# Layer-0 MLP stage: rescheduling of the biased residual copy (x2b) and of the x1 and h2 loads across the steps of a block

A Trainium2 kernel in raw Bass, reviewed for correctness before it was run.

## The reference

~~~python
import numpy as np
import jax
import jax.numpy as jnp
def _softmax(x, axis=-1):
    return jax.nn.softmax(x, axis=axis)
def _gelu(x):
    return jax.nn.gelu(x, approximate=True)
def _silu(x):
    return jax.nn.silu(x)
def _sigmoid(x):
    return jax.nn.sigmoid(x)
def _layernorm(x, axis=-1, eps=1e-05):
    m = jnp.mean(x, axis=axis, keepdims=True)
    v = jnp.var(x, axis=axis, keepdims=True)
    return (x - m) / jnp.sqrt(v + eps)
def _scatter_add(tgt, idx, src, axis=0):
    return tgt.at[idx].add(src)
def _segment_sum(src, seg, n):
    return jax.ops.segment_sum(src, seg, n)
kernel_name = 'mk_cond_seq_d2_seqx_r2_7925ff'
def setup_inputs(seed: int=0):
    np.random.seed(seed)
    _w = jnp.asarray
    def _rec_inputs():
        import jax
        import jax.numpy as jnp
        _rk = jax.random.key(seed)
        x = -0.0002928 + 1 * jax.random.normal(jax.random.fold_in(_rk, 1), (4, 1024, 512), jnp.float32)
        _lenS = 1024 - jax.random.randint(jax.random.fold_in(_rk, 7), (4,), 0, max(1, 1024 // 4) + 1, jnp.int32)
        _lenS2 = 1024 - jax.random.randint(jax.random.fold_in(_rk, 8), (4,), 0, max(1, 1024 // 4) + 1, jnp.int32)
        cond_1024 = 0.00786388 + 1.0143 * jax.random.normal(jax.random.fold_in(_rk, 11), (4, 512), jnp.float32)
        _validS = jnp.arange(1024)[None, :] < _lenS[:, None]
        _validS2 = jnp.arange(1024)[None, :] < _lenS2[:, None]
        _causal = jnp.tril(jnp.ones((1024, 1024), dtype=bool))
        mask_BxS_bf1 = jnp.ones((4, 1024), dtype=bool)
        return (x, cond_1024, mask_BxS_bf1)
    x, cond_1024, mask_BxS_bf1 = _rec_inputs()
    def _L0_cond_setup():
        import jax, jax.numpy as jnp
        import numpy as np
        EPS = 1e-05
        NEG_INF = -1e+30
        def layer_norm(x, g, b):
            mu = jnp.mean(x, axis=-1, keepdims=True)
            var = jnp.var(x, axis=-1, keepdims=True)
            return (x - mu) * jax.lax.rsqrt(var + EPS) * g + b
        B, L, D, H, F = (2, 1024, 512, 16, 2048)
        key = jax.random.key(seed)
        ks = jax.random.split(key, 12)
        s = 0.02
        return {'x': jax.random.normal(ks[0], (B, L, D), jnp.float32), 'torus_dist': jax.random.uniform(ks[1], (1, L, L), jnp.float32), 'time_emb': jax.random.normal(ks[2], (B, D), jnp.float32), 'mask': jnp.ones((B, L), dtype=bool), 'ln1_g': jnp.ones((D,), jnp.float32), 'ln1_b': jnp.zeros((D,), jnp.float32), 'Wqkv': jax.random.normal(ks[3], (D, 3 * D), jnp.float32) * s, 'Wout': jax.random.normal(ks[4], (D, D), jnp.float32) * s, 'torus_scale': jnp.full((H,), 0.1, jnp.float32), 'ln2_g': jnp.ones((D,), jnp.float32), 'ln2_b': jnp.zeros((D,), jnp.float32), 'W1': jax.random.normal(ks[5], (D, F), jnp.float32) * s, 'b1': jnp.zeros((F,), jnp.float32), 'W2': jax.random.normal(ks[6], (F, D), jnp.float32) * s, 'b2': jnp.zeros((D,), jnp.float32), 'Wt': jax.random.normal(ks[7], (D, 2 * D), jnp.float32) * s, 'bt': jnp.zeros((2 * D,), jnp.float32)}
    _L0_cond_all = _L0_cond_setup()
    _L0_cond_in = {k: v for k, v in _L0_cond_all.items() if k in ('torus_dist', 'ln1_g', 'ln1_b', 'Wqkv', 'Wout', 'torus_scale', 'ln2_g', 'ln2_b', 'W1', 'b1', 'W2', 'b2', 'Wt', 'bt')}
    del _L0_cond_all
    def _L1_cond_setup():
        import jax, jax.numpy as jnp
        import numpy as np
        from jax import lax
        EPS = 1e-05
        RMS_EPS = 1e-06
        def act_quant(x):
            s = 127.0 / jnp.clip(jnp.max(jnp.abs(x), axis=-1, keepdims=True), EPS)
            xq = jnp.clip(jnp.round(x * s), -128, 127) / s
            return x + lax.stop_gradient(xq - x)
        def weight_quant(w):
            s = 1.0 / jnp.clip(jnp.mean(jnp.abs(w)), EPS)
            wq = jnp.clip(jnp.round(w * s), -1, 1) / s
            return w + lax.stop_gradient(wq - w)
        def bitlinear(x, w, b):
            return act_quant(x) @ weight_quant(w).T + b
        def rmsnorm(x, g):
            return x * lax.rsqrt(jnp.mean(x * x, axis=-1, keepdims=True) + RMS_EPS) * g
        def adaln(x, c, g, w, b):
            emb = bitlinear(c[:, None, :], w, b)
            scale, shift = jnp.split(emb, 2, axis=-1)
            return rmsnorm(x, g) * (1 + scale) + shift
        key = jax.random.key(seed)
        ks = jax.random.split(key, 16)
        B, T, D, H, FF, CD = (2, 1024, 512, 16, 2048, 512)
        p = lambda k, shp: jax.random.normal(k, shp, jnp.float32) * 0.02
        return {'x': jax.random.normal(ks[0], (B, T, D), jnp.float32), 'c': jax.random.normal(ks[1], (B, CD), jnp.float32), 'g1': jnp.ones((D,), jnp.float32), 'w_ada1': p(ks[2], (2 * D, CD)), 'b_ada1': jnp.zeros((2 * D,), jnp.float32), 'w_qkv': p(ks[3], (3 * D, D)), 'b_qkv': jnp.zeros((3 * D,), jnp.float32), 'w_proj': p(ks[4], (D, D)), 'b_proj': jnp.zeros((D,), jnp.float32), 'g2': jnp.ones((D,), jnp.float32), 'w_ada2': p(ks[5], (2 * D, CD)), 'b_ada2': jnp.zeros((2 * D,), jnp.float32), 'w_fc1': p(ks[6], (FF, D)), 'b_fc1': jnp.zeros((FF,), jnp.float32), 'w_fc2': p(ks[7], (D, FF)), 'b_fc2': jnp.zeros((D,), jnp.float32)}
    _L1_cond_all = _L1_cond_setup()
    _L1_cond_in = {k: v for k, v in _L1_cond_all.items() if k in ('g1', 'w_ada1', 'b_ada1', 'w_qkv', 'b_qkv', 'w_proj', 'b_proj', 'g2', 'w_ada2', 'b_ada2', 'w_fc1', 'b_fc1', 'w_fc2', 'b_fc2')}
    del _L1_cond_all
    return {'x': x, 'cond_1024': cond_1024, 'mask_BxS_bf1': mask_BxS_bf1, 'L0_cond_torus_dist': _L0_cond_in['torus_dist'], 'L0_cond_ln1_g': _L0_cond_in['ln1_g'], 'L0_cond_ln1_b': _L0_cond_in['ln1_b'], 'L0_cond_Wqkv': _L0_cond_in['Wqkv'], 'L0_cond_Wout': _L0_cond_in['Wout'], 'L0_cond_torus_scale': _L0_cond_in['torus_scale'], 'L0_cond_ln2_g': _L0_cond_in['ln2_g'], 'L0_cond_ln2_b': _L0_cond_in['ln2_b'], 'L0_cond_W1': _L0_cond_in['W1'], 'L0_cond_b1': _L0_cond_in['b1'], 'L0_cond_W2': _L0_cond_in['W2'], 'L0_cond_b2': _L0_cond_in['b2'], 'L0_cond_Wt': _L0_cond_in['Wt'], 'L0_cond_bt': _L0_cond_in['bt'], 'L1_cond_g1': _L1_cond_in['g1'], 'L1_cond_w_ada1': _L1_cond_in['w_ada1'], 'L1_cond_b_ada1': _L1_cond_in['b_ada1'], 'L1_cond_w_qkv': _L1_cond_in['w_qkv'], 'L1_cond_b_qkv': _L1_cond_in['b_qkv'], 'L1_cond_w_proj': _L1_cond_in['w_proj'], 'L1_cond_b_proj': _L1_cond_in['b_proj'], 'L1_cond_g2': _L1_cond_in['g2'], 'L1_cond_w_ada2': _L1_cond_in['w_ada2'], 'L1_cond_b_ada2': _L1_cond_in['b_ada2'], 'L1_cond_w_fc1': _L1_cond_in['w_fc1'], 'L1_cond_b_fc1': _L1_cond_in['b_fc1'], 'L1_cond_w_fc2': _L1_cond_in['w_fc2'], 'L1_cond_b_fc2': _L1_cond_in['b_fc2']}
def reference(x, cond_1024, mask_BxS_bf1, L0_cond_torus_dist, L0_cond_ln1_g, L0_cond_ln1_b, L0_cond_Wqkv, L0_cond_Wout, L0_cond_torus_scale, L0_cond_ln2_g, L0_cond_ln2_b, L0_cond_W1, L0_cond_b1, L0_cond_W2, L0_cond_b2, L0_cond_Wt, L0_cond_bt, L1_cond_g1, L1_cond_w_ada1, L1_cond_b_ada1, L1_cond_w_qkv, L1_cond_b_qkv, L1_cond_w_proj, L1_cond_b_proj, L1_cond_g2, L1_cond_w_ada2, L1_cond_b_ada2, L1_cond_w_fc1, L1_cond_b_fc1, L1_cond_w_fc2, L1_cond_b_fc2):
    import jax
    import jax.numpy as jnp
    def _L0_cond_ref(x, torus_dist, time_emb, mask, ln1_g, ln1_b, Wqkv, Wout, torus_scale, ln2_g, ln2_b, W1, b1, W2, b2, Wt, bt):
        import jax, jax.numpy as jnp
        import numpy as np
        EPS = 1e-05
        NEG_INF = -1e+30
        def layer_norm(x, g, b):
            mu = jnp.mean(x, axis=-1, keepdims=True)
            var = jnp.var(x, axis=-1, keepdims=True)
            return (x - mu) * jax.lax.rsqrt(var + EPS) * g + b
        B, L, D = x.shape
        H = torus_scale.shape[0]
        hd = D // H
        tp = jax.nn.gelu(time_emb) @ Wt + bt
        scale, shift = jnp.split(tp, 2, axis=-1)
        h = layer_norm(x, ln1_g, ln1_b) * (1.0 + scale[:, None, :]) + shift[:, None, :]
        qkv = (h @ Wqkv).reshape(B, L, 3, H, hd)
        q = jnp.transpose(qkv[:, :, 0], (0, 2, 1, 3))
        k = jnp.transpose(qkv[:, :, 1], (0, 2, 1, 3))
        v = jnp.transpose(qkv[:, :, 2], (0, 2, 1, 3))
        scores = jnp.einsum('bhqd,bhkd->bhqk', q, k) / np.sqrt(hd).astype(np.float32)
        scores = scores - torus_dist[:, None, :, :] * torus_scale[None, :, None, None]
        pad = ~mask[:, None, None, :]
        scores = jnp.where(pad, NEG_INF, scores)
        attn = jax.nn.softmax(scores, axis=-1)
        attn = jnp.nan_to_num(attn, nan=0.0)
        out = jnp.einsum('bhqk,bhkd->bhqd', attn, v)
        out = jnp.transpose(out, (0, 2, 1, 3)).reshape(B, L, D)
        x = x + out @ Wout
        h2 = layer_norm(x, ln2_g, ln2_b)
        x = x + (jax.nn.gelu(h2 @ W1 + b1) @ W2 + b2)
        return x
    def _L1_cond_ref(x, c, g1, w_ada1, b_ada1, w_qkv, b_qkv, w_proj, b_proj, g2, w_ada2, b_ada2, w_fc1, b_fc1, w_fc2, b_fc2):
        import jax, jax.numpy as jnp
        import numpy as np
        from jax import lax
        EPS = 1e-05
        RMS_EPS = 1e-06
        def act_quant(x):
            s = 127.0 / jnp.clip(jnp.max(jnp.abs(x), axis=-1, keepdims=True), EPS)
            xq = jnp.clip(jnp.round(x * s), -128, 127) / s
            return x + lax.stop_gradient(xq - x)
        def weight_quant(w):
            s = 1.0 / jnp.clip(jnp.mean(jnp.abs(w)), EPS)
            wq = jnp.clip(jnp.round(w * s), -1, 1) / s
            return w + lax.stop_gradient(wq - w)
        def bitlinear(x, w, b):
            return act_quant(x) @ weight_quant(w).T + b
        def rmsnorm(x, g):
            return x * lax.rsqrt(jnp.mean(x * x, axis=-1, keepdims=True) + RMS_EPS) * g
        def adaln(x, c, g, w, b):
            emb = bitlinear(c[:, None, :], w, b)
            scale, shift = jnp.split(emb, 2, axis=-1)
            return rmsnorm(x, g) * (1 + scale) + shift
        B, T, D = x.shape
        H = 16
        hd = D // H
        xn = adaln(x, c, g1, w_ada1, b_ada1)
        qkv = bitlinear(xn, w_qkv, b_qkv).reshape(B, T, 3, H, hd)
        q, k, v = (qkv[:, :, i].transpose(0, 2, 1, 3) for i in range(3))
        attn = jax.nn.softmax(jnp.einsum('bhqd,bhkd->bhqk', q, k) * hd ** (-0.5), axis=-1)
        o = jnp.einsum('bhqk,bhkd->bhqd', attn, v).transpose(0, 2, 1, 3).reshape(B, T, D)
        x = x + bitlinear(o, w_proj, b_proj)
        xn = adaln(x, c, g2, w_ada2, b_ada2)
        h = jax.nn.gelu(bitlinear(xn, w_fc1, b_fc1), approximate=False)
        x = x + bitlinear(h, w_fc2, b_fc2)
        return x
    x = _L0_cond_ref(x, L0_cond_torus_dist, cond_1024, mask_BxS_bf1, L0_cond_ln1_g, L0_cond_ln1_b, L0_cond_Wqkv, L0_cond_Wout, L0_cond_torus_scale, L0_cond_ln2_g, L0_cond_ln2_b, L0_cond_W1, L0_cond_b1, L0_cond_W2, L0_cond_b2, L0_cond_Wt, L0_cond_bt)
    x = _L1_cond_ref(x, cond_1024, L1_cond_g1, L1_cond_w_ada1, L1_cond_b_ada1, L1_cond_w_qkv, L1_cond_b_qkv, L1_cond_w_proj, L1_cond_b_proj, L1_cond_g2, L1_cond_w_ada2, L1_cond_b_ada2, L1_cond_w_fc1, L1_cond_b_fc1, L1_cond_w_fc2, L1_cond_b_fc2)
    return x
_drawn_inputs = setup_inputs
def setup_inputs(seed=0):
    import zlib
    import numpy as np
    out = dict(_drawn_inputs(seed))
    spreads = {'L0_cond_ln1_g': (1.0, 0.6),
     'L0_cond_ln1_b': (0.0, 0.363),
     'L0_cond_torus_scale': (0.10000000149011612, 0.6),
     'L0_cond_ln2_g': (1.0, 0.2),
     'L0_cond_ln2_b': (0.0, 0.369),
     'L0_cond_b1': (0.0, 0.1),
     'L0_cond_b2': (0.0, 0.1),
     'L0_cond_bt': (0.0, 0.391),
     'L1_cond_g1': (1.0, 0.6),
     'L1_cond_b_ada1': (0.0, 0.8),
     'L1_cond_b_qkv': (0.0, 0.295),
     'L1_cond_b_proj': (0.0, 0.1),
     'L1_cond_g2': (1.0, 0.6),
     'L1_cond_b_ada2': (0.0, 0.573),
     'L1_cond_b_fc1': (0.0, 0.1),
     'L1_cond_b_fc2': (0.0, 0.1)}
    factors = {'L0_cond_torus_dist': 184.953}
    for name, (base, spread) in spreads.items():
        noise = np.random.default_rng([zlib.crc32(name.encode()), seed]).standard_normal(out[name].shape)
        drawn = base * np.exp(spread * noise) if base else spread * noise
        out[name] = jnp.asarray(drawn.astype(out[name].dtype))
    for name, factor in factors.items():
        out[name] = (out[name] * factor).astype(out[name].dtype)
    return out
~~~

## The kernel before

This version passed the check below.

Parts that the change does not touch are left out, as marked.

~~~python
from contextlib import ExitStack
import concourse.bass as bass
from concourse import mybir
F32, F32R, BF16, U8 = mybir.dt.float32, mybir.dt.float32r, mybir.dt.bfloat16, mybir.dt.uint8
ACT, ALU, AX = mybir.ActivationFunctionType, mybir.AluOpType, mybir.AxisListType
P = 128
B, L, D, H, F = 4, 1024, 512, 16, 2048
HD = D // H
T = B * L
DC, FC, LT = D // P, F // P, L // P
BLK = 512
NBLK, TPB = T // BLK, BLK // P
NT = T // P
INV_SQRT_HD = float(HD) ** -0.5
LN_EPS, RMS_EPS, Q_EPS = 1e-5, 1e-6, 1e-5
ROUND = 12582912.0
NEG = 1e30
class Sem:
    def __init__(self, handle):
        self.h, self.n, self.base = handle, 0, 0
    def up(self, by=1):
        self.n += by
# ... lines 23 to 72 left out
class Kernel:
# ... lines 74 to 78 left out
    def new_sem(self):
        self.made += 1
        return Sem(self.ctx.enter_context(self.nc.semaphore(f"s{self.made}")))
class Stage:
# ... lines 83 to 97 left out
    def sb(self, name, shape, dt=F32):
        return self.ctx.enter_context(self.nc.sbuf_tensor(f"{name}", shape, dt))
    def ps(self, name, shape, dt=F32):
        return self.ctx.enter_context(self.nc.psum_tensor(f"{name}", shape, dt))
# ... lines 102 to 112 left out
def stage_qkv0(K):
    nc, a, pe, dve, act, pool, sp = K.nc, K.a, K.pe, K.dve, K.act, K.pool, K.sp
    with Stage(K, "A") as S:
# ... lines 116 to 136 left out
        N_CONST = 7
        def load_x(i):
            x, s = xs.take(sp, i, 1, (s_turned, DC * (i + 1)))
            nc.sync.dma_start(x[:], x_rows[i * BLK:(i + 1) * BLK, :].rearrange("(t p) d -> p t d", p=P)).then_inc(*s.up(16))
        def load_w(j):
            t, s = wtmp.take(sp, j, 1, (s_wlo, j + 1))
            nc.sync.dma_start(t[:], a["L0_cond_Wqkv"][:, j * D:(j + 1) * D].rearrange("(c p) n -> p c n", p=P)).then_inc(*s.up(16))
        def sync_program():
# ... lines 145 to 153 left out
            for i in range(NBLK):
# ... lines 155 to 163 left out
                for t in range(TPB):
                    buf, s = vst.of(TPB * i + t)
                    sp.wait_ge(s_v, TPB * i + t + 1)
                    nc.sync.dma_start(K.v_s[i * BLK + t * P:i * BLK + (t + 1) * P, :], buf[:]).then_inc(*s.up(16))
            qst.done(sp)
            vst.done(sp)
# ... lines 170 to 241 left out
        def stats(i):
# ... lines 243 to 249 left out
            dve.settle()
            nc.vector.tensor_scalar(v, mv[:, :, 1], 1.0, LN_EPS, ALU.mult, ALU.add).then_inc(*s_var.up())
        def normalise(i):
            x, mv = xs.at[i][0], mean[i % 2]
# ... lines 254 to 258 left out
            dve.settle()
            nc.vector.tensor_scalar(t_, t_, -0.5, 1.5, ALU.mult, ALU.add).then_inc(*dve.own.up())
            dve.settle()
            nc.vector.tensor_tensor(r, r, t_, ALU.mult).then_inc(*dve.own.up())
# ... lines 263 to 271 left out
        def vector_program():
# ... lines 273 to 278 left out
            dve.wait_ge(s_cond, 1)
            nc.vector.tensor_tensor(tp[:], pt[:], btT[:].unsqueeze(2).to_broadcast([P, 2 * DC, B]), ALU.add).then_inc(*dve.own.up())
            dve.settle()
            nc.vector.tensor_scalar(tp[:, 0:DC, :], tp[:, 0:DC, :], 1.0, None, ALU.add).then_inc(*dve.own.up())
            dve.settle()
            nc.vector.tensor_tensor(K.G0[:], tp[:, 0:DC, :], l1g[:].unsqueeze(2).to_broadcast([P, DC, B]), ALU.mult)
            nc.vector.tensor_tensor(K.B0[:], tp[:, 0:DC, :], l1b[:].unsqueeze(2).to_broadcast([P, DC, B]), ALU.mult).then_inc(*dve.own.up())
            dve.settle()
            nc.vector.tensor_tensor(K.B0[:], K.B0[:], tp[:, DC:, :], ALU.add).then_inc(*s_mod.up())
            nc.vector.tensor_scalar(K.cpad[:], mkr8[:], -NEG, NEG, ALU.mult, ALU.add).then_inc(*dve.own.up())
            low_half(0)
            w_split_lo(1)
# ... lines 291 to 323 left out
PAIR, GRP = 2, 4
QW = L // 4
HALF = LT // 2
N_HEADS = B * H
N_PAIRS = N_HEADS // PAIR
N_TILES = N_HEADS * LT
def stage_attention(K, lay):
# ... lines 331 to 333 left out
    V_LAG = 3 + LT + 1
    by_act = (True, False, True, False, True) * 3 + (True,)
    with Stage(K, f"T{lay}") as S:
# ... lines 337 to 363 left out
        def load_pair(p):
# ... lines 365 to 370 left out
            for n, (qp, kp) in enumerate((("hi", "hi"), ("hi", "lo"), ("lo", "hi"))):
                rows = slice(n * HD, (n + 1) * HD)
                nc.sync.dma_start(qs[rows, :, :].bitcast(F32), part("q", qp)).then_inc(*s_q.up(16))
                nc.sync.dma_start(ks[rows, :, :].bitcast(F32), part("k", kp)).then_inc(*s_k.up(16))
            if bias:
                for j in range(PAIR):
# ... lines 377 to 482 left out
        def minimum(s):
# ... lines 484 to 491 left out
            if bias:
                dve.wait_ge(s_bias, s + 1)
                nc.vector.tensor_tensor_reduce(sn[:], sp_r.at[s][:], bt[s % 2][:], 1.0, 3.4e38, ALU.add, ALU.min, m).then_inc(*s_min.up())
            else:
                nc.vector.tensor_scalar(sn[:], sp_r.at[s][:], 1.0, None, ALU.mult, ALU.min, m).then_inc(*s_min.up())
# ... lines 497 to 541 left out
def rstd_start(K, v, var, scale, eps, s_var):
    K.nc.vector.tensor_scalar(v, var, scale, eps, ALU.mult, ALU.add).then_inc(*s_var.up())
def rstd_pow(K, r, v, s_pow):
    K.nc.gpsimd.tensor_tensor(r, v, K.mhalf[:, 0:1], ALU.pow).then_inc(*s_pow.up())
def rstd_end(K, v, r, t):
    nc, dve = K.nc, K.dve
    nc.vector.tensor_scalar(t, r, r, v, ALU.mult, ALU.mult).then_inc(*dve.own.up())
    dve.settle()
    nc.vector.tensor_scalar(t, t, -0.5, 1.5, ALU.mult, ALU.add).then_inc(*dve.own.up())
    dve.settle()
    nc.vector.tensor_tensor(r, r, t, ALU.mult).then_inc(*dve.own.up())
    dve.settle()
SRC = {"qkv": "w_qkvT", "proj": "w_projT", "fc1": "w_fc1T", "fc2": "w_fc2T", "ada1": "w_ada1T", "ada2": "w_ada2T"}
SHAPE = {"qkv": (D, 3 * D), "proj": (D, D), "fc1": (D, F), "fc2": (F, D), "ada1": (D, 2 * D), "ada2": (D, 2 * D)}
TERN_ORDER = ((4, "ada1"), (5, "ada2"), (0, "qkv"), (1, "proj"), (2, "fc1"), (3, "fc2"))
CH = 2 * D
# ... lines 558 to 563 left out
N_MLP_W = F // 256
def stage_mlp0(K):
    nc, a, pe, dve, act, pool, sp = K.nc, K.a, K.pe, K.dve, K.act, K.pool, K.sp
    outer = ExitStack()
    with outer:
        sb = lambda name, shape, dt=F32: outer.enter_context(nc.sbuf_tensor(name, shape, dt))
# ... lines 570 to 574 left out
def stage_outproj(K, w1h, w1l, w2h, w2l, raw_b):
    nc, a, pe, dve, act, pool, sp = K.nc, K.a, K.pe, K.dve, K.act, K.pool, K.sp
    with Stage(K, "C") as S:
# ... lines 578 to 592 left out
        TAIL = 9
# ... lines 594 to 616 left out
        def sync_program():
# ... lines 618 to 626 left out
            for s in range(NT + TAIL):
# ... lines 628 to 633 left out
                if 0 <= s - 4 < NT:
                    i = s - 4
                    sp.wait_ge(s_xb, i + 1)
                    buf, sem = xb.of(i)
                    nc.sync.dma_start(K.x1_s[i * P:(i + 1) * P, :], buf[:]).then_inc(*sem.up(16))
                if 0 <= s - 7 < NT:
# ... lines 640 to 642 left out
                    for buf_r, half in ((hi, "hi"), (lo, "lo")):
                        buf, sem = buf_r.of(i)
                        nc.sync.dma_start(K.h2_s[half][:, rows].rearrange("(c p) t -> p c t", p=P), buf[:].bitcast(F32)).then_inc(*sem.up(16))
            for r in (xb, hi, lo):
                r.done(sp)
# ... lines 648 to 692 left out
        def scalar_program():
            split_hi(0)
            split_hi(1)
            for s in range(NT + TAIL):
# ... lines 697 to 700 left out
                if s < NT:
                    o_high(s)
                if s % 2 == 0 and 2 + s // 2 < len(pieces_w):
                    split_hi(2 + s // 2)
        def o_low(i):
# ... lines 706 to 714 left out
        def residual(i):
            x = x_l.ready(dve, i)
            dve.wait_ge(s_mm, i + 1)
            nc.vector.tensor_tensor(x[:], pm_r.at[i][:], x[:], ALU.add).then_inc(*s_x.up())
        def normalise(i):
            t = st[i % 8]
            dve.wait_ge(s_rs, i + 1)
            if i >= 2:
                dve.wait_ge(s_Tx, i - 1)
            nc.vector.tensor_scalar(xh[i % 2][:], x_l.at[i][0][:], t[:, 6:7], t[:, 9:10], ALU.subtract, ALU.mult).then_inc(*s_xh.up())
        def vector_program():
            split_lo(0)
            split_lo(1)
            for s in range(NT + TAIL):
                if 0 <= s - 2 < NT:
                    i = s - 2
                    dve.wait_ge(s_x, i + 1)
                    nc.vector.bn_stats(st[i % 8][:, 0:6], x_l.at[i][0][:]).then_inc(*s_bn.up())
                if s < NT:
                    o_low(s)
                if 0 <= s - 2 < NT:
                    i = s - 2
                    dve.wait_ge(s_bn, i + 1)
                    nc.vector.bn_aggr(st[i % 8][:, 6:8], st[i % 8][:, 0:6]).then_inc(*s_ag.up())
                if s % 2 == 0 and 2 + s // 2 < len(pieces_w):
                    split_lo(2 + s // 2)
                if 0 <= s - 6 < NT:
# ... lines 742 to 746 left out
        def inverse_root(i):
            t = st[i % 8]
            v, r, w = t[:, 8:9], t[:, 9:10], t[:, 10:11]
            pool.wait_ge(s_ag, i + 1)
            nc.gpsimd.tensor_scalar(v, t[:, 7:8], 1.0, LN_EPS, ALU.mult, ALU.add).then_inc(*pool.own.up())
            pool.settle()
            nc.gpsimd.tensor_tensor(r, v, K.mhalf[:, 0:1], ALU.pow).then_inc(*pool.own.up())
            pool.settle()
            nc.gpsimd.tensor_scalar(w, r, r, v, ALU.mult, ALU.mult).then_inc(*pool.own.up())
            pool.settle()
            nc.gpsimd.tensor_scalar(w, w, -0.5, 1.5, ALU.mult, ALU.add).then_inc(*pool.own.up())
            pool.settle()
            nc.gpsimd.tensor_tensor(r, r, w, ALU.mult).then_inc(*s_rs.up())
        def gpsimd_program():
            pool.wait_ge(s_vec, 48)
            for i in range(NT):
                inverse_root(i)
                buf = xb.room(pool, i)
                nc.gpsimd.tensor_tensor(buf[:], x_l.at[i][0][:], b2b[:], ALU.add).then_inc(*s_xb.up())
        sync_program()
        tensor_program()
# ... lines 768 to 770 left out
def stage_fc0(K, w1h, w1l, w2h, w2l, raw_b):
    nc, a, pe, dve, act, pool, sp = K.nc, K.a, K.pe, K.dve, K.act, K.pool, K.sp
    LAG = 2
    with Stage(K, "M") as S:
        raw = Loads(raw_b, [S.sem() for _ in range(2)])
        b1T = S.sb("b1T", [P, FC])
        hi_l, lo_l = S.loads("mhi", 2, [P, DC, BLK], F32R), S.loads("mlo", 2, [P, DC, BLK], F32R)
        gf = [S.sb(f"gf{i}", [P, BLK]) for i in range(2)]
        gh = [S.sb(f"gh{i}", [P, BLK], F32R) for i in range(3)]
        gl = [S.sb(f"gl{i}", [P, BLK], F32R) for i in range(3)]
        bpb, xb2 = S.sb("bpb", [P, D]), S.sb("xb2", [P, D])
        s_bpb, s_xb, s_xbst = S.sem(), S.sem(), S.sem()
        x_l = S.loads("xM", 4, [P, D])
        tern = S.stores("tern", 2, [P, 2 * D], BF16)
        pf_r = S.ps_ring("pf", 3, [P, BLK])
        pacc = [S.ps(f"pacc{i}", [P, D]) for i in range(4)]
        misc = S.ps("pmisc", [P, D])
        asum, wsc = S.sb("asum", [P, 16]), S.sb("wsc", [P, 1])
        cn2, cm2, cs, ct2 = S.sb("cn2", [64, D]), S.sb("cm", [64, 1]), S.sb("cs", [B, 1]), S.sb("ct", [64, 2])
        cn, cm = cn2[0:B, :], cm2[0:B, :]
        half_rows = [slice(32 * half, 32 * half + B) for half in range(2)]
        cqT = S.sb("cqT", [P, DC, B], BF16)
        s_b1, s_cond, s_em, s_emst = S.sem(), S.sem(), S.sem(), S.sem()
        s_f1, s_gf, s_gh, s_gl, s_f2, s_x2, s_xst = (S.sem() for _ in range(7))
        s_asum, s_tot, s_totr, s_tern, s_raw, s_cn, s_cT, s_cq, s_ada, s_emb, s_embr = (S.sem() for _ in range(11))
        work = []
# ... lines 797 to 811 left out
        N_STEP = NBLK * FC
        def load_h2(i):
            cols = slice(i * BLK, (i + 1) * BLK)
            for r, half in ((hi_l, "hi"), (lo_l, "lo")):
                buf, s = r.take(sp, i, 1, (s_f1, FC * (i + 1)))
                nc.sync.dma_start(buf[:].bitcast(F32), K.h2_s[half][:, cols].rearrange("(c p) t -> p c t", p=P)).then_inc(*s.up(16))
        def sync_work(kind, i, n, c, piece):
            if kind == "emb":
                j = i - 4
                sp.wait_ge(s_emb, 2 * j + 2)
                for half, r in enumerate(half_rows):
                    nc.sync.dma_start(K.emb_s[j + 1][:, half, :], cn2[r, :]).then_inc(*s_emst.up(16))
                if j == 0:
                    sp.wait_ge(s_emst, 32)
                    load_ada_bias("L1_cond_b_ada2")
                return
            if kind == "mean":
                return
            rows, cols, wide = piece
            buf, s = raw.take(sp, (kind, n, c), 1, (s_raw, at[kind, n, c] + 1))
            nc.sync.dma_start(buf[:].rearrange("p (c n) -> p c n", n=wide), a[SRC[n]][rows, cols].rearrange("(c p) n -> p c n", p=P)).then_inc(*s.up(16))
        def load_ada_bias(name):
            for half, r in enumerate(half_rows):
                nc.sync.dma_start(cn2[r, :], a[name][half * D:(half + 1) * D].partition_broadcast(B)).then_inc(*s_em.up(16))
        def sync_store(kind, i, n, c, piece):
            if kind != "tern" or n.startswith("ada"):
                return
            rows, cols, wide = piece
            k = at["store", n, c]
            buf, s = tern.of(k)
            sp.wait_ge(s_tern, k + 1)
            nc.sync.dma_start(K.tern_s[n][rows, cols].rearrange("(c p) n -> p c n", p=P),
                              buf[:].rearrange("p (c n) -> p c n", n=wide)).then_inc(*s.up(16))
        def sync_program():
            load_h2(0)
            nc.sync.dma_start(b1T[:], a["L0_cond_b1_cols"]).then_inc(*s_b1.up(16))
            nc.sync.dma_start(bpb[:], a["L1_cond_b_proj"].partition_broadcast(P)).then_inc(*s_bpb.up(16))
            for r in half_rows:
                nc.sync.dma_start(cn2[r, :], a["cond_1024"]).then_inc(*s_cond.up(16))
            sync_work(*work[0])
            for u in range(N_STEP):
                i, f = divmod(u, FC)
                if u == 1:
                    sp.wait_ge(s_cT, 1)
                    load_ada_bias("L1_cond_b_ada1")
                if f == 0 and i > 0:
                    store_x2(i - 1)
                if u + 1 < len(work):
                    sync_work(*work[u + 1])
                if 1 <= u <= len(work):
                    sync_store(*work[u - 1])
                if f == 4:
                    for t in range(TPB):
                        rows = slice(i * BLK + t * P, i * BLK + (t + 1) * P)
                        x, s = x_l.take(sp, (i, t), 1, (s_xst, 16 * (TPB * i + t + 1)), (s_xb, TPB * i + t + 1))
                        nc.sync.dma_start(x[:], K.x1_s[rows, :]).then_inc(*s.up(16))
                    if i + 1 < NBLK:
                        load_h2(i + 1)
            store_x2(NBLK - 1)
            sp.wait_ge(s_xst, 16 * NT)
            sp.wait_ge(s_xbst, 16 * NT)
            sp.wait_ge(s_emst, 64)
            tern.done(sp)
        def store_x2(i):
            for t in range(TPB):
                rows = slice(i * BLK + t * P, i * BLK + (t + 1) * P)
                sp.wait_ge(s_x2, TPB * i + t + 1)
                if TPB * i + t:
                    sp.wait_ge(s_xst, 16 * (TPB * i + t))
                nc.sync.dma_start(K.x2_s[rows, :], x_l.at[i, t][0][:]).then_inc(*s_xst.up(16))
                sp.wait_ge(s_xb, TPB * i + t + 1)
                nc.sync.dma_start(K.x2b_s[rows, :], xb2[:]).then_inc(*s_xbst.up(16))
        def fc1(u):
            i, f = divmod(u, FC)
            h, l = hi_l.ready(pe, i), lo_l.ready(pe, i)
            ps = pf_r.take(pe, u, (s_gf, u + 1))
            for n, (w, x) in enumerate(((w1h, h), (w1h, l), (w1l, h))):
                for d in range(DC):
                    op = nc.tensor.matmul(ps[:], w[:, d, f * P:(f + 1) * P], x[:, d, :], start=n + d == 0, stop=n == 2 and d == DC - 1)
            op.then_inc(*s_f1.up())
        def fc2(u):
            i, f = divmod(u, FC)
            h, l = gh[u % 3], gl[u % 3]
            pe.wait_ge(s_gl, u + 1)
            for t in range(TPB):
                if f == 0:
                    pe.wait_ge(s_x2, TPB * (i - 1) + t + 1 if i else 0)
                for n, (x, w) in enumerate(((h, w2h), (h, w2l), (l, w2h))):
                    op = nc.tensor.matmul(pacc[t][:], x[:, t * P:(t + 1) * P], w[:, f, :], start=f == 0 and n == 0, stop=f == FC - 1 and n == 2)
                op.then_inc(*s_f2.up())
        def tensor_work(kind, i, n, c, piece):
            if kind == "mean":
                q = [m for _, m in TERN_ORDER].index(n)
                pe.wait_ge(s_asum, sum(len(pieces(m)) for _, m in TERN_ORDER[:q + 1]))
                if q >= 2:
                    pe.wait_ge(s_totr, q)
                    pe.wait_ge(s_embr, 4)
                elif q == 1:
                    pe.wait_ge(s_embr, 2)
                else:
                    pe.wait_ge(s_cq, 1)
                nc.tensor.matmul(misc[:, 0:len(pieces(n))], K.ones[:], asum[:, 0:len(pieces(n))], start=True, stop=True).then_inc(*s_tot.up())
            if kind == "tern" and n.startswith("ada"):
                k = at["store", n, c]
                pe.wait_ge(s_tern, k + 1)
                pe.wait_ge(s_totr, i - 3)
                for half in range(2):
                    op = nc.tensor.matmul(misc[32 * half:32 * half + B, :], cqT[:, c, :], tern.of(k)[0][:, half * D:(half + 1) * D],
                                          start=c == 0, stop=c == DC - 1)
                op.then_inc(*s_ada.up())
        def tensor_program():
            pe.wait_ge(s_cn, 1)
            for c in range(DC):
                op = nc.tensor.matmul(misc[:, c * B:(c + 1) * B], cn[:, c * P:(c + 1) * P], K.ident[0:B, 0:B], start=True, stop=True)
            op.then_inc(*s_cT.up())
            for u in range(N_STEP + LAG):
                if u < N_STEP:
# ... lines 929 to 933 left out
        def scalar_program():
            act.wait_ge(s_b1, 16)
            for u in range(N_STEP):
                f = u % FC
                act.wait_ge(s_f1, u + 1)
                if u >= 2:
# ... lines 940 to 945 left out
        def vector_work(kind, i, n, c, piece):
            q = [m for _, m in TERN_ORDER].index(n)
            if kind == "sum":
                buf = raw.ready(dve, (kind, n, c))
                if c == 0 and q:
                    dve.wait_ge(s_tot, q)
                nc.vector.tensor_reduce(asum[:, c:c + 1], buf[:], AX.X, ALU.add, apply_absolute_value=True).then_inc(*s_asum.up())
                dve.wait_ge(s_asum, s_asum.n - s_asum.base)
                nc.vector.engine_nop().then_inc(*s_raw.up())
            elif kind == "mean":
                rows, cols = SHAPE[n]
                w = K.wmean[:, i:i + 1]
                dve.wait_ge(s_tot, q + 1)
                nc.vector.tensor_reduce(w, misc[:, 0:len(pieces(n))], AX.X, ALU.add).then_inc(*s_totr.up())
                dve.wait_ge(s_totr, q + 1)
                nc.vector.tensor_scalar(w, w, 1.0 / (rows * cols), Q_EPS, ALU.mult, ALU.max).then_inc(*dve.own.up())
                dve.settle()
                nc.vector.reciprocal(wsc[:], w).then_inc(*dve.own.up())
                dve.settle()
            elif kind == "tern":
                buf, k = raw.ready(dve, (kind, n, c)), at["store", n, c]
                nc.vector.tensor_scalar(buf[:], buf[:], wsc[:], ROUND, ALU.mult, ALU.add).then_inc(*dve.own.up())
                dve.settle()
                nc.vector.tensor_scalar(buf[:], buf[:], ROUND, 1.0, ALU.subtract, ALU.min).then_inc(*dve.own.up())
                dve.settle()
                if k >= 2:
                    m, cc = tern_of[k - 2]
                    if m.startswith("ada"):
                        dve.wait_ge(s_ada, k - 1)
                    else:
                        tern_room(k)
                nc.vector.tensor_scalar(tern.of(k)[0][:], buf[:], -1.0, None, ALU.max).then_inc(*s_tern.up())
                dve.wait_ge(s_tern, k + 1)
                nc.vector.engine_nop().then_inc(*s_raw.up())
            else:
                j = i - 4
                dve.wait_ge(s_em, 32 * (j + 1))
                dve.wait_ge(s_ada, DC * (j + 1))
                for r in half_rows:
                    nc.vector.tensor_scalar(ct2[r, j:j + 1], cm2[r, :], K.wmean[r, i:i + 1], 1.0 / 127.0, ALU.mult, ALU.mult).then_inc(*dve.own.up())
                dve.settle()
                for half, r in enumerate(half_rows):
                    nc.vector.scalar_tensor_tensor(cn2[r, :], misc[r, :], ct2[r, j:j + 1], cn2[r, :],
                                                   ALU.mult, ALU.add).then_inc(*s_embr.up())
                    dve.wait_ge(s_embr, 2 * j + half + 1)
                    nc.vector.tensor_scalar(cn2[r, :], cn2[r, :], 1.0 if half == 0 else 0.0, None, ALU.add).then_inc(*s_emb.up())
        tern_of = {k: (n, c) for (kind, n, c), k in at.items() if kind == "store"}
        n_ada = 2 * DC
        def tern_room(k):
            sem = tern.sems[k % 2]
            before = sum(1 for m in range(n_ada, k) if m % 2 == k % 2)
            dve.wait_ge(sem, 16 * before)
        def vector_program():
            dve.wait_ge(s_cond, 32)
            for r in half_rows:
                nc.vector.tensor_reduce(cm2[r, :], cn2[r, :], AX.X, ALU.max, apply_absolute_value=True).then_inc(*dve.own.up())
            dve.settle()
            for r in half_rows:
                nc.vector.tensor_scalar(cm2[r, :], cm2[r, :], Q_EPS, None, ALU.max).then_inc(*dve.own.up())
            dve.settle()
            nc.vector.reciprocal(cs[:], cm).then_inc(*dve.own.up())
            dve.settle()
            nc.vector.tensor_scalar(cs[:], cs[:], 127.0, None, ALU.mult).then_inc(*dve.own.up())
            dve.settle()
            nc.vector.tensor_scalar(cn, cn, cs[:, 0:1], ROUND, ALU.mult, ALU.add).then_inc(*dve.own.up())
            dve.settle()
            nc.vector.tensor_scalar(cn, cn, ROUND, 127.0, ALU.subtract, ALU.min).then_inc(*s_cn.up())
            dve.wait_ge(s_cT, 1)
            nc.vector.tensor_copy(cqT[:], misc[:, 0:DC * B].rearrange("p (c b) -> p c b", b=B)).then_inc(*s_cq.up())
            for u in range(N_STEP + LAG):
                if u < N_STEP:
                    dve.wait_ge(s_gh, u + 1)
                    if u >= 3:
                        dve.wait_ge(s_f2, TPB * (u - 2))
                    nc.vector.tensor_tensor(gl[u % 3][:], gf[u % 2][:], gh[u % 3][:], ALU.subtract).then_inc(*s_gl.up())
                i, f = divmod(u - LAG, FC)
                if u >= LAG and f == FC - 1:
                    for t in range(TPB):
                        x = x_l.ready(dve, (i, t))
                        dve.wait_ge(s_f2, TPB * (u - LAG) + t + 1)
                        nc.vector.tensor_tensor(x[:], pacc[t][:], x[:], ALU.add).then_inc(*s_x2.up())
                    dve.wait_ge(s_bpb, 16)
                    for t in range(TPB):
                        k = TPB * i + t
                        dve.wait_ge(s_x2, k + 1)
                        if k:
                            dve.wait_ge(s_xbst, 16 * k)
                        nc.vector.tensor_tensor(xb2[:], x_l.at[i, t][0][:], bpb[:], ALU.add).then_inc(*s_xb.up())
                if u < len(work):
                    vector_work(*work[u])
        sync_program()
        tensor_program()
        scalar_program()
        vector_program()
def load_ada(K, S, i, s_g, s_b):
    nc, sp = K.nc, K.sp
    G, Sh, gg = S.sb(f"Gada{i}", [P, B, D]), S.sb(f"Sada{i}", [P, B, D]), S.sb(f"gada{i}", [P, D])
    nc.sync.dma_start(gg[:], K.a[f"L1_cond_g{i}"].partition_broadcast(P)).then_inc(*s_g.up(16))
    def load(b):
        nc.sync.dma_start(G[:, b, :], K.emb_s[i][b, 0, :].partition_broadcast(P)).then_inc(*s_b[b].up(16))
        nc.sync.dma_start(Sh[:, b, :], K.emb_s[i][b, 1, :].partition_broadcast(P)).then_inc(*s_b[b].up(16))
    def ready(b, s_G):
        K.pool.wait_ge(s_g, 16)
        K.pool.wait_ge(s_b[b], 32)
        nc.gpsimd.tensor_tensor(G[:, b, :], G[:, b, :], gg[:], ALU.mult).then_inc(*s_G.up())
    return G, Sh, load, ready
def step_of(K, src, step, sc, s_step):
    nc, dve = K.nc, K.dve
    nc.vector.tensor_reduce(step, src, AX.X, ALU.max, apply_absolute_value=True).then_inc(*dve.own.up())
    dve.settle()
    nc.vector.tensor_scalar(step, step, Q_EPS, 1.0 / 127.0, ALU.max, ALU.mult).then_inc(*dve.own.up())
    dve.settle()
    nc.vector.reciprocal(sc, step).then_inc(*s_step.up())
def stage_qkv1(K):
    nc, a, pe, dve, act, pool, sp = K.nc, K.a, K.pe, K.dve, K.act, K.pool, K.sp
    with Stage(K, "D") as S:
        wq = S.sb("wtqkv", [P, DC, 3 * D], BF16)
        bT, bqT, bvb = S.sb("bqkT", [P, 2 * DC]), S.sb("bqT", [P, DC]), S.sb("bvb", [P, D])
        x_l = S.loads("xD", 6, [P, D])
        xn, jk = [S.sb(f"xnD{i}", [P, D]) for i in range(4)], [S.sb(f"jkD{i}", [P, D]) for i in range(3)]
        junk = S.sb("sqD", [P, D])
        xq = [S.sb(f"xqD{i}", [P, D], BF16) for i in range(3)]
        sm = [S.sb(f"smD{i}", [P, 8]) for i in range(8)]
        dg = [S.sb(f"dgD{i}", [P, P]) for i in range(3)]
        xT = [S.sb(f"xTD{i}", [P, DC, BLK], BF16) for i in range(3)]
        tb = [S.sb(f"TbD{i}", [P, 2, BLK]) for i in range(2)]
        dq = [S.sb(f"dqD{i}", [P, TPB]) for i in range(3)]
        tm = [S.sb(f"tmD{i}", [P, BLK]) for i in range(3)]
        qst, vst = S.stores("qstageD", 4, [P, 2, BLK], F32R, 2), S.stores("vstageD", 2, [P, D])
        ps_r, pt_r, pb = S.ps_ring("pD", 4, [P, BLK]), S.ps_ring("ptD", 2, [P, DC * P], BF16), [S.ps(f"pbD{i}", [P, BLK]) for i in range(2)]
        s_w, s_b, s_g, s_sq, s_var, s_pow, s_xn, s_xm, s_step, s_jk, s_xq, s_dq, s_dg = (S.sem() for _ in range(13))
        s_T, s_xT, s_bc, s_tb, s_mm, s_tm, s_qhi, s_qlo, s_v, s_G, s_bq = (S.sem() for _ in range(11))
        s_ada = [S.sem() for _ in range(B)]
        N_GRP = 2 * DC + TPB
        TAIL = 9
        def load_x(i):
            x, s = x_l.take(sp, i, 1, (s_xn, i + 1))
            nc.sync.dma_start(x[:], K.x2_s[i * P:(i + 1) * P, :]).then_inc(*s.up(16))
        nc.sync.dma_start(bT[:], a["L1_cond_b_qkv_cols"][:, 0:2 * DC]).then_inc(*s_b.up(16))
        nc.sync.dma_start(bvb[:], a["L1_cond_b_qkv"][2 * D:3 * D].partition_broadcast(P)).then_inc(*s_b.up(16))
        G, Sh, load_b, ready_b = load_ada(K, S, 1, s_g, s_ada)
        def groups(s):
            i, q = divmod(s - 7, TPB)
            return [(i, j) for j in range(3 * q, 3 * q + 3)] if 0 <= i < NBLK else []
        def sync_program():
            load_x(0)
# ... lines 1092 to 1097 left out
            for s in range(NT + TAIL):
                if s + 4 < NT:
                    load_x(s + 4)
                for i, j in groups(s - 1):
                    if j < 2 * DC:
# ... lines 1103 to 1105 left out
                        for n, part in enumerate(("hi", "lo")):
                            nc.sync.dma_start(K.qk_s[w, part][c * P:(c + 1) * P, i * BLK:(i + 1) * BLK],
                                              buf[:, n, :].bitcast(F32)).then_inc(*sem.up(16))
                    else:
                        t = j - 2 * DC
                        buf, sem = vst.of(TPB * i + t)
                        sp.wait_ge(s_v, TPB * i + t + 1)
                        nc.sync.dma_start(K.v_s[i * BLK + t * P:i * BLK + (t + 1) * P, :], buf[:]).then_inc(*sem.up(16))
            qst.done(sp)
            vst.done(sp)
        def turn(i):
# ... lines 1117 to 1122 left out
            pe.wait_ge(s_dg, i + 1)
            if t == 0 and blk >= 2:
                pe.wait_ge(s_tb, 2 * (blk - 1))
            nc.tensor.matmul(pb[blk % 2][:, t * P:(t + 1) * P], K.ones[:], dg[i % 3][:], start=True, stop=True).then_inc(*s_bc.up())
# ... lines 1127 to 1144 left out
        def scalar_program():
            for s in range(NT + TAIL):
                if s < NT:
                    x = x_l.ready(act, s)
                    if s >= 8:
                        act.wait_ge(s_dq, s - 7)
# ... lines 1151 to 1181 left out
        def vector_program():
            dve.wait_ge(s_b, 32)
            nc.vector.tensor_scalar(bqT[:], bT[:, 0:DC], -INV_SQRT_HD, None, ALU.mult).then_inc(*s_bq.up())
            for s in range(NT + TAIL):
# ... lines 1186 to 1188 left out
                if 0 <= s - 1 < NT:
# ... lines 1190 to 1194 left out
                    if i >= 4:
                        dve.wait_ge(s_jk, i - 3)
                    nc.vector.scalar_tensor_tensor(xn[i % 4][:], x_l.at[i][0][:], t[:, 2:3], G[:, b, :], ALU.mult, ALU.mult).then_inc(*s_xn.up())
                if 0 <= s - 2 < NT:
                    i = s - 2
                    dve.wait_ge(s_xm, i + 1)
                    step_of(K, xn[i % 4][:], sm[i % 8][:, 4:5], sm[i % 8][:, 5:6], s_step)
                for i, j in groups(s):
# ... lines 1203 to 1209 left out
                    else:
                        t = j - 2 * DC
                        buf = vst.room(dve, TPB * i + t)
                        dve.wait_ge(s_mm, N_GRP * i + j + 1)
                        nc.vector.scalar_tensor_tensor(buf[:], ps_r.at[i, j][:], dq[i % 3][:, t:t + 1], bvb[:], ALU.mult, ALU.add).then_inc(*s_v.up())
                for i, j in groups(s):
                    if j < 2 * DC:
# ... lines 1217 to 1219 left out
                        dve.wait_ge(s_qhi, u + 1)
                        nc.vector.scalar_tensor_tensor(sg[:, 1, :], tm[u % 3][:], bcol, sg[:, 0, :], ALU.add, ALU.subtract).then_inc(*s_qlo.up())
                if 0 <= s - 3 < NT:
                    i = s - 3
# ... lines 1224 to 1227 left out
                    nc.vector.tensor_scalar(xq[i % 3][:], jk[i % 3][:], ROUND, 127.0, ALU.subtract, ALU.min).then_inc(*s_xq.up())
                    if t == 0 and blk >= 3:
                        dve.wait_ge(s_v, TPB * (blk - 2))
                    nc.vector.tensor_scalar(dq[blk % 3][:, t:t + 1], sm[i % 8][:, 4:5], K.wmean[:, 0:1], 1.0, ALU.mult, ALU.mult).then_inc(*s_dq.up())
        def gpsimd_program():
            for s in range(NT + TAIL):
                if s < NT and s % LT == 0:
                    ready_b(s // LT, s_G)
                if s < NT:
                    pool.wait_ge(s_var, s + 1)
                    rstd_pow(K, sm[s % 8][:, 2:3], sm[s % 8][:, 1:2], s_pow)
                if 0 <= s - 1 < NT:
                    i = s - 1
                    b = i * P // L
                    pool.wait_ge(s_xn, i + 1)
                    nc.gpsimd.tensor_tensor(xn[i % 4][:], xn[i % 4][:], Sh[:, b, :], ALU.add).then_inc(*s_xm.up())
                if 0 <= s - 3 < NT:
                    i = s - 3
# ... lines 1246 to 1255 left out
def stage_mlp1(K):
    nc, a, pe, dve, act, pool, sp = K.nc, K.a, K.pe, K.dve, K.act, K.pool, K.sp
    with Stage(K, "F") as S:
# ... lines 1259 to 1283 left out
        TAIL = 7
        def col(i, c):
            return sm[i % 12][:, c:c + 1]
        def load_tile(i):
            rows = slice(i * P, (i + 1) * P)
            o, s = o_l.take(sp, i, 1, (s_jo, i + 1))
            nc.sync.dma_start(o[:], K.o_s[rows, :]).then_inc(*s.up(16))
            x, s = x_l.take(sp, i, 1, (s_x3, i + 1))
            nc.sync.dma_start(x[:], K.x2b_s[rows, :]).then_inc(*s.up(16))
        load_tile(0)
        nc.sync.dma_start(wp[:], K.tern_s["proj"].rearrange("(c p) n -> p c n", p=P)).then_inc(*s_wp.up(16))
# ... lines 1295 to 1466 left out
        def residual(i):
            x = x_l.ready(dve, i)
            dve.wait_ge(s_pp, i + 1)
            if i >= 4:
                dve.wait_ge(s_xb, i - 3)
                dve.wait_ge(s_sq, i - 3)
            dve.settle()
            nc.vector.scalar_tensor_tensor(x3[i % 4][:], pp[:], col(i, 2), x[:], ALU.mult, ALU.add).then_inc(*s_x3.up())
        def times_g(i):
            b = i * P // L
# ... lines 1477 to 1481 left out
        def normalise(i):
            dve.wait_ge(s_rs, i + 1)
            dve.wait_ge(s_xg, i + 1)
            nc.vector.scalar_tensor_tensor(xn[i % 3][:], xn[i % 3][:], col(i, 5), Sh[:, i * P // L, :], ALU.mult, ALU.add).then_inc(*dve.own.up())
        def inverse_scale(i):
            dve.wait_ge(s_sx, i + 1)
# ... lines 1488 to 1500 left out
        def output(i):
            dve.wait_ge(s_xb, i + 1)
            dve.wait_ge(s_f2, 2 * (i + 1))
            dve.settle()
            buf = xo.of(i)[0]
            nc.vector.scalar_tensor_tensor(buf[:], p2[:], col(i, 15), buf[:], ALU.mult, ALU.add).then_inc(*s_y.up())
        def vector_program():
            nc.vector.reciprocal(winv[:], K.wmean[:, 2:3]).then_inc(*dve.own.up())
# ... lines 1509 to 1556 left out
        def inverse_root(i):
            v, r, t = col(i, 4), col(i, 5), col(i, 6)
            pool.wait_ge(s_sq, i + 1)
            nc.gpsimd.tensor_scalar(v, col(i, 3), 1.0 / D, RMS_EPS, ALU.mult, ALU.add).then_inc(*pool.own.up())
            pool.settle()
            nc.gpsimd.tensor_tensor(r, v, K.mhalf[:, 0:1], ALU.pow).then_inc(*pool.own.up())
            pool.settle()
            nc.gpsimd.tensor_scalar(t, r, r, v, ALU.mult, ALU.mult).then_inc(*pool.own.up())
            pool.settle()
            nc.gpsimd.tensor_scalar(t, t, -0.5, 1.5, ALU.mult, ALU.add).then_inc(*pool.own.up())
            pool.settle()
            nc.gpsimd.tensor_tensor(r, r, t, ALU.mult).then_inc(*s_rs.up())
        def gpsimd_program():
            for i in range(NT):
# ... lines 1571 to 1575 left out
                buf = xo.room(pool, i)
                nc.gpsimd.tensor_tensor(buf[:], x3[i % 4][:], bf2[:], ALU.add).then_inc(*s_xb.up())
        sync_program()
        tensor_program()
# ... lines 1580 to 1582 left out
def build_program(nc, a, out):
    top = ExitStack()
    with top:
        K = Kernel(nc, top, a, out)
        def scratch(name, shape, dt=F32):
            return nc.dram_tensor(name, shape, dt, kind="Internal").ap()
# ... lines 1589 to 1594 left out
        sb = lambda name, shape, dt=F32: top.enter_context(nc.sbuf_tensor(name, shape, dt))
# ... lines 1596 to 1605 left out
def kernel(**inputs):
# ... lines 1607 to 1619 left out
    for n, v in arrays.items():
        feeds["in_" + n] = v
        aps[n] = nc.dram_tensor("in_" + n, v.shape, mybir.dt.from_np(v.dtype), kind="ExternalInput").ap()
    out = nc.dram_tensor("out_x", (B, L, D), F32, kind="ExternalOutput").ap()
# ... lines 1624 to 1627 left out
~~~

## The change

At the end of each block of 512 rows, the stage used to form and store the four biased copies `x2 + b_proj` in one burst, through the single buffer `xb2`, so the Vector engine waited for a DMA between each pair. The new version keeps the residual adds and the `x2` stores at the block boundary and spreads the four biased adds and their stores over steps 2 to 5 of the next block, one per step. The load of the next `h2` block stays at step 4. The x1 loads move from step 4 to step 8, after the last reader of the old tiles, and the last block's biased copies are done after the loop.

~~~diff
--- before.py
+++ after.py
@@ -855,33 +855,39 @@
                     sp.wait_ge(s_cT, 1)
                     load_ada_bias("L1_cond_b_ada1")
                 if f == 0 and i > 0:
                     store_x2(i - 1)
+                if i > 0 and 0 <= f - 2 < TPB:
+                    store_x2b(i - 1, f - 2)
                 if u + 1 < len(work):
                     sync_work(*work[u + 1])
                 if 1 <= u <= len(work):
                     sync_store(*work[u - 1])
-                if f == 4:
+                if f == 4 and i + 1 < NBLK:
+                    load_h2(i + 1)
+                if f == 8:
                     for t in range(TPB):
-                        rows = slice(i * BLK + t * P, i * BLK + (t + 1) * P)
+                        rows = rows_of(i, t)
                         x, s = x_l.take(sp, (i, t), 1, (s_xst, 16 * (TPB * i + t + 1)), (s_xb, TPB * i + t + 1))
                         nc.sync.dma_start(x[:], K.x1_s[rows, :]).then_inc(*s.up(16))
-                    if i + 1 < NBLK:
-                        load_h2(i + 1)
             store_x2(NBLK - 1)
+            for t in range(TPB):
+                store_x2b(NBLK - 1, t)
             sp.wait_ge(s_xst, 16 * NT)
             sp.wait_ge(s_xbst, 16 * NT)
             sp.wait_ge(s_emst, 64)
             tern.done(sp)
+        def rows_of(i, t):
+            return slice(i * BLK + t * P, i * BLK + (t + 1) * P)
         def store_x2(i):
             for t in range(TPB):
-                rows = slice(i * BLK + t * P, i * BLK + (t + 1) * P)
                 sp.wait_ge(s_x2, TPB * i + t + 1)
                 if TPB * i + t:
                     sp.wait_ge(s_xst, 16 * (TPB * i + t))
-                nc.sync.dma_start(K.x2_s[rows, :], x_l.at[i, t][0][:]).then_inc(*s_xst.up(16))
-                sp.wait_ge(s_xb, TPB * i + t + 1)
-                nc.sync.dma_start(K.x2b_s[rows, :], xb2[:]).then_inc(*s_xbst.up(16))
+                nc.sync.dma_start(K.x2_s[rows_of(i, t), :], x_l.at[i, t][0][:]).then_inc(*s_xst.up(16))
+        def store_x2b(i, t):
+            sp.wait_ge(s_xb, TPB * i + t + 1)
+            nc.sync.dma_start(K.x2b_s[rows_of(i, t), :], xb2[:]).then_inc(*s_xbst.up(16))
         def fc1(u):
             i, f = divmod(u, FC)
             h, l = hi_l.ready(pe, i), lo_l.ready(pe, i)
             ps = pf_r.take(pe, u, (s_gf, u + 1))
@@ -994,8 +1000,15 @@
         def tern_room(k):
             sem = tern.sems[k % 2]
             before = sum(1 for m in range(n_ada, k) if m % 2 == k % 2)
             dve.wait_ge(sem, 16 * before)
+        def with_bias(i, t):
+            k = TPB * i + t
+            dve.wait_ge(s_bpb, 16)
+            dve.wait_ge(s_x2, k + 1)
+            if k:
+                dve.wait_ge(s_xbst, 16 * k)
+            nc.vector.tensor_tensor(xb2[:], x_l.at[i, t][0][:], bpb[:], ALU.add).then_inc(*s_xb.up())
         def vector_program():
             dve.wait_ge(s_cond, 32)
             for r in half_rows:
                 nc.vector.tensor_reduce(cm2[r, :], cn2[r, :], AX.X, ALU.max, apply_absolute_value=True).then_inc(*dve.own.up())
@@ -1023,17 +1036,14 @@
                     for t in range(TPB):
                         x = x_l.ready(dve, (i, t))
                         dve.wait_ge(s_f2, TPB * (u - LAG) + t + 1)
                         nc.vector.tensor_tensor(x[:], pacc[t][:], x[:], ALU.add).then_inc(*s_x2.up())
-                    dve.wait_ge(s_bpb, 16)
-                    for t in range(TPB):
-                        k = TPB * i + t
-                        dve.wait_ge(s_x2, k + 1)
-                        if k:
-                            dve.wait_ge(s_xbst, 16 * k)
-                        nc.vector.tensor_tensor(xb2[:], x_l.at[i, t][0][:], bpb[:], ALU.add).then_inc(*s_xb.up())
+                if u >= FC + 2 and 0 <= u % FC - 2 < TPB:
+                    with_bias(u // FC - 1, u % FC - 2)
                 if u < len(work):
                     vector_work(*work[u])
+            for t in range(TPB):
+                with_bias(NBLK - 1, t)
         sync_program()
         tensor_program()
         scalar_program()
         vector_program()
~~~

## The check

The check is the build for the chip, then a run in the instruction-level simulator with its race detector on. The run must end, and the outputs must be finite and agree with the reference within bounds. The ways it can end:

A. it passes
B. a data race: two accesses to the same memory (SBUF, PSUM or DRAM) that nothing orders, a PSUM bank conflict among them
C. a semaphore race: a wait that different increments can meet, or an increment or clear that is not ordered with a wait and can change what the wait sees
D. deadlock or hang: instructions wait on each other for ever, whether the build finds the cycle, the simulator stops, or the run times out
E. NaN or inf turns up in an output or on the way
F. wrong values: finite, but they differ from the reference by more than the check allows
G. a read of memory that was never written or still holds another tile's data, or an access out of bounds
H. the build refuses the kernel: no space, an operand or instruction that the hardware rules do not allow, or a check of the builder such as low-precision accumulation
I. the chip stops the program with an error

## The review, before the run

The arithmetic is unchanged; only the order on the sync queue and the Vector queue moves. The risks are therefore a missing or repeated trip, a tile reused too early, or a cycle between SP and DVE. Here FC = 16, TPB = 4, NBLK = 8, LAG = 2 and N_STEP = 128.

**Trips.** The residual of block i runs at DVE step 16i+17, which is step 1 of block i+1. `if u >= FC + 2 and 0 <= u % FC - 2 < TPB` fires at u = 16(i+1)+2..5 and calls `with_bias(i, 0..3)` for i = 0..6. Steps 128 and 129 give -2 and -1, so nothing fires there. Block 7's residual runs at u = 129, and the loop after it covers `NBLK - 1`. SP mirrors this with `store_x2b(i - 1, f - 2)` for i = 1..7, then block 7 after the loop. That is 32 adds and 32 stores, which matches `sp.wait_ge(s_xbst, 16 * NT)`.

**xb2, one buffer.** DVE writes copy k after `dve.wait_ge(s_xbst, 16 * k)`. SP issues store k after `s_xb` reaches k+1. Only one store is in flight, so no partial increments from a later DMA can satisfy the wait. Safe.

**x_l, four buffers.** The residual writes in place. `with_bias` reads after `dve.wait_ge(s_x2, k + 1)`, and the `x2` store reads after `s_x2`. The reload at f == 8 takes the slot of (i-1, t) under both `s_xst` and `s_xb` conditions. SP has also passed `s_xb` for all four tiles at f = 2..5. The reload at SP step 16i+8 comes well before its use at DVE step 16i+17. Safe.

**s_xst.** `store_x2` still waits for all earlier stores before each new one, so the count is unambiguous.

**hi_l / lo_l.** `load_h2(i + 1)` still sits at f == 4. It needs `s_f1` at 16i, which is the end of fc1 for block i-1. PE first uses the new tile at step 16(i+1). Safe.

**Deadlock, the place of least trust.**
- SP at step u = 16i+f now waits for the biased add of DVE step u. That add precedes `vector_work(*work[u])`. To reach it, DVE must finish `work[u-1]`, whose load SP issued at step u-2.
- DVE step u with t ≥ 1 waits for the store issued at SP step u-1. That store stands before `sync_work` and `sync_store` in the step. With t = 0 it needs a store from the previous block.
- `raw.take` for `work[u+1]` needs at most `work[u-1]` to be released. `tern_room` for `work[u]` needs a store of at most `work[u-2]`, which SP issues at step u-1. Neither points forward.
- The "emb" item is the sharp case, because SP at step w-1 blocks on `s_emb`, produced by DVE step w. If the hidden work list puts the second one at w = 19, DVE step 19 first runs `with_bias(0, 1)`, which needs store 0. SP issues that store at step 18 before it enters the emb wait. The same order holds for any w.
- At f == 0, `store_x2` waits for DVE step 16i+1. That residual needs no SP work later than step 16i-1.
- After the loop, SP and DVE alternate over `s_xb` and `s_xbst` for k = 28..31. Store 27 was issued at SP step 117.

**PE.** The accumulators are still released by `s_x2`, and `fc2` waits on the same counts. Nothing moves between PE and DVE in PSUM.

**Scope and build.** `rows_of`, `store_x2b` and `with_bias` are closures defined before the programs are called. `x_l.at` is filled by `sync_program`, which is built before `vector_program`. Within SP, `take` for block i-1 precedes `store_x2(i - 1)`. No shape or dtype changes and no new allocation.

**Values.** The same operands and operations are used, so the numerics are identical. `bpb` is guarded by `s_bpb` on each call.

What remains is the unseen ring helper and work list, which the change uses in the same way as before.

Chances: A 0.93, B 0.02, C 0.01, D 0.02, E 0.002, F 0.01, G 0.003, H 0.004, I 0.001.

Forecast: A.

## The result

The version passed the check. It also gave the right result on a Trainium2 chip.

## An earlier try

An earlier version of this change deadlocked:

~~~text
DeadlockException: Deadlock detected!
simulate(): machine quiescent with 42 timeline(s) still parked — deadlock:
  core 0 I-21401: parked on SemWait { wait: SyncWait { sync_type: semaphore, id: 140, ant_name: Some("s41"), wait_mode: sem_ge_imm, wait_value: Some(4), wait_reg: None }, receive_overhead_ns: 0 }
  core 0 I-22349: parked on DeviceAcquire { device: Engine { engine: PE, component: WAIT_STAGE }, role: OTHER, parts: DeviceParts { mask: 65535, mode: 0 } }
  core 0 I-22349: parked on SemWait { wait: SyncWait { sync_type: semaphore, id: 127, ant_name: Some("s28"), wait_mode: sem_ge_imm, wait_value: Some(469), wait_reg: None }, receive_overhead_ns: 29 }
  core 0 I-22350: parked on DeviceAcquire { device: Engine { engine: PE, component: WAIT_STAGE }, role: OTHER, parts: DeviceParts { mask: 65535, mode: 0 } }
  core 0 I-22351: parked on DeviceAcquire { device: Engine { engine: PE, component: WAIT_STAGE }, role: OTHER, parts: DeviceParts { mask: 65535, mode: 0 } }
  core 0 I-22352: parked on DeviceAcquire { device: Engine { engine: PE, component: WAIT_STAGE }, role: OTHER, parts: DeviceParts { mask: 65535, mode: 0 } }
[cut]
~~~

From that version to this one:

~~~diff
--- before.py
+++ after.py
@@ -850,24 +850,24 @@
                 nc.sync.dma_start(cn2[r, :], a["cond_1024"]).then_inc(*s_cond.up(16))
             sync_work(*work[0])
             for u in range(N_STEP):
                 i, f = divmod(u, FC)
                 if u == 1:
                     sp.wait_ge(s_cT, 1)
                     load_ada_bias("L1_cond_b_ada1")
                 if f == 0 and i > 0:
                     store_x2(i - 1)
+                if i > 0 and 0 <= f - 2 < TPB:
+                    store_x2b(i - 1, f - 2)
                 if u + 1 < len(work):
                     sync_work(*work[u + 1])
                 if 1 <= u <= len(work):
                     sync_store(*work[u - 1])
-                if i > 0 and 0 <= f - 3 < TPB:
-                    store_x2b(i - 1, f - 3)
                 if f == 4 and i + 1 < NBLK:
                     load_h2(i + 1)
                 if f == 8:
                     for t in range(TPB):
                         rows = rows_of(i, t)
                         x, s = x_l.take(sp, (i, t), 1, (s_xst, 16 * (TPB * i + t + 1)), (s_xb, TPB * i + t + 1))
                         nc.sync.dma_start(x[:], K.x1_s[rows, :]).then_inc(*s.up(16))
             store_x2(NBLK - 1)
             for t in range(TPB):
~~~

## Which parts matter

Each of these was run through the same check:

- the change without its part at lines 1027 to 1036 (from `dve.wait_ge(s_bpb, 16)`) of the kernel before: deadlocked ("DeadlockException: Deadlock detected! / simulate(): machine quiescent with 41 timeline(s) still parked — deadlock: /   core 0 I-21403: parked on SemWait { wait: SyncWait { sync_type: semaphore, id: 140, ant_name: Some("s41"), wait_mode: sem_ge_imm, wait_value: Some(4), wait_reg: None }, receive_overhead_ns: 0 }")

## Why

The numbers could hardly change, since the operands and operations are the same. The risk lay in the order between the sync queue (SP) and the Vector queue (DVE), and the two failing runs decide that point.

**Where the queues meet.** Biased copy t of block i-1 is made at DVE step 16i+2+t. In that step `with_bias` stands before `vector_work(*work[u])`. For t ≥ 1 it first waits on `dve.wait_ge(s_xbst, 16 * k)`, so it needs store t-1. In this version SP issues store t-1 at step 16i+2+t-1, and the call stands before `sync_work(*work[u + 1])`.

That order matters because of the "emb" item. If it is item w, SP reaches it at step w-1 and stops on `sp.wait_ge(s_emb, 2 * j + 2)`. DVE raises `s_emb` at step w.

**The count.** The work list is left out. The code gives four pieces per ada weight: `stop=c == DC - 1` and `n_ada = 2 * DC`. If each weight is listed as four sums, a mean, four terns and an emb, the second emb is item 19.

- **This version.** SP step 18 issues store 0 and then stops for the emb. DVE step 19 first runs `with_bias(0, 1)`, which needs store 0. That store is already issued, so DVE reaches the emb and SP goes on.
- **The earlier try.** Its call was `store_x2b(i - 1, f - 3)`, after `sync_work` and `sync_store`, so store 0 was issued at SP step 19. On SP the emb wait of step 18 comes before store 0. On DVE the wait for store 0 comes before the emb work of step 19. SP waits for DVE's emb, and DVE waits for SP's store.
- **The run with the DVE part put back.** The burst stands at DVE step 17. Its third copy needs `s_xbst` at 32, hence store 1, which SP issues at step 19. SP is stopped at step 18 on the emb, which DVE raises only at step 19. The cycle is the same one, one copy later.

**What the messages add.** Both runs show a wait on "s41" for 4. That fits `2 * j + 2` with j = 1 if this semaphore started from zero. In declaration order `s_gl` lies 13 before `s_emb`, and PE is parked on "s28", which is 13 before "s41". That fits fc2 in `pe.wait_ge(s_gl, u + 1)`, starved by a stopped DVE. If so, the value 469 includes a base, because `s_gl` rises by only 128 in this stage.

**`xb2`, one buffer.** Copy k is written after all k earlier stores have counted 16 each, and store k is issued after `s_xb` reaches k+1. Dropping the `s_xbst` wait would let an add overwrite a tile still being stored (not run).

**`x_l`, four tiles.** The old tile's last reader to be issued is now the biased add at steps 2 to 5. Each `take` at f == 8 names `(s_xb, TPB * i + t + 1)`, by the look of the hidden helper as the condition for the next reload of that slot, and SP has by then also waited on `s_xb` for each store. Against the biased add the tile is then guarded twice.

**The last block.** The adds of block 7 move behind the DVE loop, and its stores stay behind the SP loop, where `store_x2(NBLK - 1)` made them before. Both queues therefore make 32 trips, as `sp.wait_ge(s_xbst, 16 * NT)` requires. Omitting only the stores would leave that wait short (not run).

**Not settled.** The fix changed both the offset, from 3 to 2, and the place in the step. By the count above, either change alone would still leave store 0 behind the emb wait, but neither was run alone. The messages are cut, and the DVE wait is not among the printed lines.

## On a chip

The result states that this version also gave the right value on a Trainium2 chip, so correctness there does not rest on the simulator alone. On chip timing, the Trainium skill's DMA page says that only the full increment of 16 means the data has landed; the code keeps to that with one `xb2` store in flight and waits at multiples of 16. Whether the new schedule is faster is not shown.

## The review in hindsight

The forecast was right. The deciding step was the one on the "emb" item: "SP at step w-1 blocks on `s_emb`, produced by DVE step w", followed by the check that "SP issues that store at step 18 before it enters the emb wait." The earlier try broke that order and deadlocked, and its wait for 4 on "s41" fits the second emb.

The sentence "The same order holds for any w" also stands up. At DVE step w the add needs at most the store of SP step w-1, and that call precedes `sync_work` in the step.

One claim could have been stronger. The review treated w = 19 as an "if", while `n_ada = 2 * DC` and the four accumulating matmuls per half of each ada weight already give ten items per weight under a plain listing. It also did not say how narrow the margin is: by the count above, one step later, or the same step after `sync_work`, would close the cycle (neither was run alone).

## What to carry to other kernels

When work with a one-buffer handshake is spread over the steps of a software pipeline, write down for each step the order of waits inside both in-order queues, not only the step numbers. Look for a queue that blocks on a result of the other queue's next step, as the emb item does here. Everything the other queue needs to reach that result must be issued before the blocking wait. Moving only one side of such a handshake deadlocked in one run above, and issuing the stores one step later and after `sync_work` in the step deadlocked in the other.
